# A change to a kernel

A Trainium2 kernel in Tile. Each change is traced through the code before it is run; then its result is given, and at the end why.

## The inputs

From the reference program:

~~~python
kernel_name = 'mk_prb_d1_jaxref_r4_c800f6'
_drawn_inputs = setup_inputs
def setup_inputs(seed: int=0):
    np.random.seed(seed)
    _w = jnp.asarray
    def _L0_attn_setup():
        import jax, jax.numpy as jnp
        import numpy as np
        B, S, D = (2, 512, 256)
        N_HEADS, N_KV_HEADS = (16, 4)
        HEAD_DIM = D // N_HEADS
        KV_GROUPS = N_HEADS // N_KV_HEADS
        ROPE_BASE = 10000.0
        def _apply_rope(t, cos, sin):
            t1, t2 = jnp.split(t, 2, axis=-1)
            return jnp.concatenate([t1 * cos - t2 * sin, t1 * sin + t2 * cos], axis=-1)
        key = jax.random.key(seed)
        ks = jax.random.split(key, 5)
        s = 0.02
        return {'x': jax.random.normal(ks[0], (B, S, D), dtype=jnp.float32), 'wq': jax.random.normal(ks[1], (D, D), dtype=jnp.float32) * s, 'wk': jax.random.normal(ks[2], (D, N_KV_HEADS * HEAD_DIM), dtype=jnp.float32) * s, 'wv': jax.random.normal(ks[3], (D, N_KV_HEADS * HEAD_DIM), dtype=jnp.float32) * s, 'wo': jax.random.normal(ks[4], (D, D), dtype=jnp.float32) * s}
    _L0_attn_in = _L0_attn_setup()
    def _L0_ffn_setup():
        import jax, jax.numpy as jnp
        import numpy as np
        B, N, D = (4, 512, 256)
        SPARSITY = 0.01
        key = jax.random.key(seed)
        k1, k2, k3 = jax.random.split(key, 3)
        x = jax.random.normal(k1, (B, N, D), dtype=jnp.float32)
        spatial = jax.random.normal(k2, (D, D), dtype=jnp.float32) * 0.02
        freq = jnp.fft.fft(spatial, axis=-1)
        k = int(D * SPARSITY)
        mag = jnp.abs(freq)
        kth = jax.lax.top_k(mag, k)[0][:, -1:]
        w_sparse = jnp.where(mag >= kth, freq, 0.0 + 0j)
        bias = jax.random.normal(k3, (D,), dtype=jnp.float32) * 0.01
        return {'x': x, 'w_freq_real': jnp.real(w_sparse).astype(jnp.float32), 'w_freq_imag': jnp.imag(w_sparse).astype(jnp.float32), 'bias': bias}
    _L0_ffn_in = _L0_ffn_setup()
    _d = {'L0_attn_x': _L0_attn_in['x'], 'L0_attn_wq': _L0_attn_in['wq'], 'L0_attn_wk': _L0_attn_in['wk'], 'L0_attn_wv': _L0_attn_in['wv'], 'L0_attn_wo': _L0_attn_in['wo'], 'L0_ffn_w_freq_real': _L0_ffn_in['w_freq_real'], 'L0_ffn_w_freq_imag': _L0_ffn_in['w_freq_imag'], 'L0_ffn_bias': _L0_ffn_in['bias']}
    _x0 = _d['L0_attn_x']
    _d['L0_attn_x'] = jax.random.normal(jax.random.fold_in(jax.random.key(seed), 1), (2, 2048, 256), dtype=_x0.dtype)
    del _x0
    return _d
def setup_inputs(seed=0):
    import zlib
    import numpy as np
    out = dict(_drawn_inputs(seed))
    spreads = {}
    factors = {'L0_attn_wq': 8.0,
     'L0_attn_wk': 8.0,
     'L0_attn_wv': 8.0,
     'L0_attn_wo': 8.0,
     'L0_ffn_bias': 27.383}
    for name, (base, spread) in spreads.items():
        noise = np.random.default_rng([zlib.crc32(name.encode()), seed]).standard_normal(out[name].shape)
        drawn = base * np.exp(spread * noise) if base else spread * noise
        out[name] = jnp.asarray(drawn.astype(out[name].dtype))
    for name, factor in factors.items():
        out[name] = (out[name] * factor).astype(out[name].dtype)
    return out
~~~

## The kernel

This version passes the check below.

~~~python
from contextlib import ExitStack
import numpy as np
import concourse.bass as bass
import concourse.tile as tile
from concourse import mybir
from concourse.masks import make_identity
from concourse._compat import with_exitstack
F32 = mybir.dt.float32
BF16 = mybir.dt.bfloat16
AF = mybir.ActivationFunctionType
ALU = mybir.AluOpType
AX = mybir.AxisListType
PSUM = bass.MemoryType.PSUM
P = 128
EPS = 1e-5
NEG = -1e30
@with_exitstack
def tile_attn_plus_spectral_ffn(
    ctx: ExitStack,
    tc: tile.TileContext,
    x: bass.AP,
    wq: bass.AP,
    wk: bass.AP,
    wv: bass.AP,
    wo: bass.AP,
    w_re: bass.AP,
    w_im: bass.AP,
    bias: bass.AP,
    rope: bass.AP,
    dft: bass.AP,
    out: bass.AP,
):
    nc = tc.nc
    _, S, D = x.shape
    B = x.shape[0]
    DH = 16
    HALF = DH // 2
    NKV = wk.shape[1] // DH
    NH = D // DH
    NG = NH // NKV
    KVD = NKV * DH
    QD = 32
    SB = 512
    NI = SB // P
    NJ = S // SB
    NK = D // P
    SCALE = DH ** -0.5
    NC = NK + 1
    HP = P // 2
    QPART = "hhmhmlm"
    KPART = "hmhlmhl"
    KC = DH * len(QPART)
    KA = KC + 3
    blocks = [(b, j) for j in range(NJ) for b in range(B)]
    NB = len(blocks)
    at_block = {bj: n for n, bj in enumerate(blocks)}
    const = ctx.enter_context(tc.tile_pool(name="const", bufs=1))
    work = ctx.enter_context(tc.tile_pool(name="work", bufs=1))
    ps_st = ctx.enter_context(tc.tile_pool(name="ps_st", bufs=3, space=PSUM))
    ps_s = ctx.enter_context(tc.tile_pool(name="ps_s", bufs=2, space=PSUM))
    ps_av = ctx.enter_context(tc.tile_pool(name="ps_av", bufs=1, space=PSUM))
    def pair_bank(name, dt=F32):
        return ps_s.tile([P, 2, SB * 4 // mybir.dt.size(dt)], dt, tag="s", name=name)
    order = ctx.enter_context(tc.manual_schedule())
    def block_rows(n):
        b, j = blocks[n]
        return x[b, j * SB : (j + 1) * SB, :].rearrange("(i p) d -> p i d", p=P)
    xt = {}
    def load_x(n):
        xt[n] = work.tile([P, NI, D], F32, tag="xt", bufs=2, name=f"xt{n}")
        nc.sync.dma_start(out=xt[n], in_=block_rows(n))
    load_x(0)
    wk_sb = const.tile([P, NK, KVD], F32, name="wk_sb")
    nc.scalar.dma_start(out=wk_sb, in_=wk.rearrange("(c p) n -> p c n", p=P))
    wq_sb = const.tile([P, NK, D], F32, name="wq_sb")
    nc.scalar.dma_start(out=wq_sb, in_=wq.rearrange("(c p) n -> p c n", p=P))
    trig = const.tile([P, S // P, 3, HALF], F32, name="trig")
    nc.sync.dma_start(out=trig, in_=rope.rearrange("p (t k d) -> p t k d", k=3, d=HALF))
    wv_sb = const.tile([P, NK, KVD], F32, name="wv_sb")
    nc.scalar.dma_start(out=wv_sb, in_=wv.rearrange("(c p) n -> p c n", p=P))
    load_x(1)
    ident = const.tile([P, P], F32, name="ident")
    make_identity(nc, ident)
    neg_half = const.tile([P, NI], F32, name="neg_half")
    nc.gpsimd.memset(neg_half, -0.5)
    spec = {}
    for name, src, tag, bufs in (
        ("wre", w_re, "att", 2), ("dc", dft[0], "att", 2),
        ("wim", w_im, "attT", 1), ("ds", dft[1], "avs", 2),
    ):
        spec[name] = work.tile([P, NK, D], F32, tag=tag, bufs=bufs, name=name)
        nc.gpsimd.dma_start(out=spec[name], in_=src.rearrange("(c p) n -> p c n", p=P))
    wo_sb = const.tile([P, NK, D], F32, name="wo_sb")
    nc.gpsimd.dma_start(out=wo_sb, in_=wo.rearrange("(c p) n -> p c n", p=P))
    bias_sb = const.tile([P, D], F32, name="bias_sb")
    nc.gpsimd.dma_start(out=bias_sb, in_=bias.partition_broadcast(P))
    ident_h = const.tile([P, P], BF16, name="ident_h")
    nc.vector.tensor_copy(ident_h, ident)
    masks = []
    for name, sign in (("mask", 1), ("mask_t", -1)):
        m = const.tile([P, P], BF16, tag=name, name=name)
        nc.gpsimd.memset(m, 0.0)
        nc.gpsimd.affine_select(
            out=m, in_=m, pattern=[[-sign, P]], compare_op=ALU.is_ge, fill=NEG, base=0,
            channel_multiplier=sign,
        )
        masks.append(m)
    mask, mask_t = masks
    rstd, shift = {}, {}
    def row_stats(n):
        mv = work.tile([P, NI, 2], F32, tag="mv", bufs=2, name=f"mv{n}")
        for i in range(NI):
            st = work.tile([P, 6], F32, tag="bn", bufs=3, name=f"bn{n}_{i}")
            nc.vector.bn_stats(st, xt[n][:, i, :])
            nc.vector.bn_aggr(mv[:, i, :], st)
        rstd[n] = work.tile([P, NI], F32, tag="rs", bufs=2, name=f"rs{n}")
        nc.gpsimd.tensor_scalar(rstd[n], mv[:, :, 1], EPS, None, ALU.add)
        nc.gpsimd.tensor_tensor(rstd[n], rstd[n], neg_half, ALU.pow)
        shift[n] = work.tile([P, NI], F32, tag="sh", bufs=2, name=f"sh{n}")
        nc.vector.scalar_tensor_tensor(
            shift[n], mv[:, :, 0], -1.0, rstd[n], ALU.mult, ALU.mult
        )
    wp = const.tile([P, NK, NC, P], F32, name="wp")
    def order_weights():
        for f in range(2):
            cols = slice(f * HP, (f + 1) * HP)
            nc.scalar.copy(
                wp[:, :, NK, cols].rearrange("p k (e h) -> p k e h", h=NKV),
                wk_sb.rearrange("p k (h e) -> p k e h", h=NKV),
            )
        for f in range(2):
            cols = slice(f * HP, (f + 1) * HP)
            for k in range(NK):
                nc.scalar.copy(
                    wp[:, k, 0:NK, cols].rearrange("p c (e h) -> p c e h", h=NKV),
                    wq_sb[:, k, :].rearrange("p (c f h e) -> p f c e h", c=NK, f=2, h=NKV)[:, f],
                )
    cs = const.tile([P, NJ, 2, SB], F32, name="cs")
    def rotary_table(j):
        ex = []
        def expand():
            for a in range(2):
                ex.append(work.tile([P, NI, P], F32, tag="raw", bufs=3, name=f"trx{j}_{a}"))
            for f in range(2):
                for a, e, k in ((0, 0, 0), (0, 1, 0), (1, 0, 2), (1, 1, 1)):
                    at = f * HP + e * QD
                    nc.vector.tensor_copy(
                        ex[a][:, :, at : at + QD].rearrange("p i (d h) -> p i d h", h=NKV),
                        trig[:, j * NI : (j + 1) * NI, k, :]
                        .unsqueeze(3)
                        .to_broadcast([P, NI, HALF, NKV]),
                    )
        def turn():
            ps = pair_bank(f"ps_tr{j}")
            for i in range(NI):
                for a in range(2):
                    nc.tensor.transpose(ps[:, a, i * P : (i + 1) * P], ex[a][:, i, :], ident)
            nc.scalar.copy(cs[:, j, :, :], ps)
        return expand, turn
    mff = const.tile([P, NK, D], F32, name="mff")
    def spectral_matrix():
        wre, wim, dc, ds_ = (spec[k] for k in ("wre", "wim", "dc", "ds"))
        neg_s = work.tile([P, NK, D], F32, tag="xr", bufs=3, name="neg_s")
        at_ = work.tile([P, NK, D], F32, tag="xr", bufs=3, name="at_")
        et_ = work.tile([P, NK, D], F32, tag="xr", bufs=3, name="et_")
        nc.gpsimd.tensor_scalar(neg_s, ds_, -1.0, None, ALU.mult)
        pieces = []
        def left(o, dst, parts):
            cols = slice(o * P, (o + 1) * P)
            ps = pair_bank(f"ps_ff{o}")[:, 0, :D]
            for a, (w, f) in enumerate(parts):
                for c in range(NK):
                    nc.tensor.matmul(
                        ps, w[:, c, cols], f[:, c, :],
                        start=(a == 0 and c == 0), stop=(a == 1 and c == NK - 1),
                    )
            nc.scalar.mul(dst[:, o, :], ps, 1.0 / D)
        def right(r):
            cols = slice(r * P, (r + 1) * P)
            ps = pair_bank(f"ps_mff{r}")[:, 0, :D]
            for a, (w, f) in enumerate(((at_, dc), (et_, neg_s))):
                for c in range(NK):
                    nc.tensor.matmul(
                        ps, w[:, c, cols], f[:, c, :],
                        start=(a == 0 and c == 0), stop=(a == 1 and c == NK - 1),
                    )
            nc.scalar.copy(mff[:, r, :], ps)
        for o in range(NK):
            pieces.append(lambda o=o: left(o, at_, ((wre, dc), (wim, ds_))))
            pieces.append(lambda o=o: left(o, et_, ((wim, dc), (wre, neg_s))))
        for r in range(NK):
            pieces.append(lambda r=r: right(r))
        return pieces
    xnT, va, kst, qst = {}, {}, {}, {}
    def project(n):
        b, j = blocks[n]
        eng = nc.vector if n == 0 else nc.gpsimd
        raw, sw, part = {}, {}, {}
        def norm():
            for i in range(NI):
                eng.tensor_scalar(
                    xt[n][:, i, :], xt[n][:, i, :], rstd[n][:, i : i + 1], shift[n][:, i : i + 1],
                    ALU.mult, ALU.add,
                )
            va[n] = const.tile([P, NI, NKV, QD], F32, tag=f"va{n}", name=f"va{n}")
            nc.gpsimd.memset(va[n], 1.0)
            kst[n] = const.tile([P, NKV, SB], BF16, tag=f"kst{n}", name=f"kst{n}")
            nc.gpsimd.memset(kst[n][96:P, :, :], 1.0)
        def transpose_x():
            xnT[n] = work.tile([P, NK, SB], F32, tag="xnT", bufs=3, name=f"xnT{n}")
            ps = pair_bank(f"ps_x{n}")
            for c in range(NK):
                for i in range(NI):
                    nc.tensor.transpose(
                        ps[:, c, i * P : (i + 1) * P], xt[n][:, i, c * P : (c + 1) * P], ident
                    )
            if n == 0:
                nc.scalar.copy(xnT[n][:, 0, :], ps[:, 0, :])
                nc.vector.tensor_copy(xnT[n][:, 1, :], ps[:, 1, :])
            else:
                nc.scalar.copy(xnT[n], ps)
        def features(c):
            ps = pair_bank(f"ps_q{n}_{c}")[:, 0, :]
            for k in range(NK):
                nc.tensor.matmul(
                    ps, wp[:, k, c, :], xnT[n][:, k, :], start=(k == 0), stop=(k == NK - 1)
                )
            raw[c] = work.tile([P, SB], F32, tag="raw", bufs=3, name=f"raw{n}_{c}")
            nc.scalar.copy(raw[c], ps)
            sw[c] = work.tile([P, SB], F32, tag="sw", bufs=3, name=f"sw{n}_{c}")
            for at in range(0, P, HP):
                one, two = slice(at, at + QD), slice(at + QD, at + HP)
                nc.sync.dma_start(out=sw[c][one, :], in_=raw[c][two, :])
                nc.sync.dma_start(out=sw[c][two, :], in_=raw[c][one, :])
        def proj_v():
            ps = pair_bank(f"ps_v{n}")[:, 0, :]
            pv = ps[:, : NI * KVD].rearrange("p (i n) -> p i n", i=NI)
            for i in range(NI):
                for k in range(NK):
                    nc.tensor.matmul(
                        pv[:, i, :], xnT[n][:, k, i * P : (i + 1) * P], wv_sb[:, k, :],
                        start=(k == 0), stop=(k == NK - 1),
                    )
            nc.scalar.copy(va[n][:, :, :, 0:DH], pv.rearrange("p i (h d) -> p i h d", d=DH))
        def queue(f):
            if n == 0:
                return (nc.scalar, nc.gpsimd)[f] if f is not None else nc.sync
            return nc.sync
        def stack(c, a_part):
            src = part[c][:, "hml".index(a_part), :]
            for a in range(len(QPART)):
                rows = slice(a * DH, (a + 1) * DH)
                if c == NK:
                    if KPART[a] == a_part:
                        queue(None).dma_start(out=kst[n][rows, :, :], in_=src[0:HP, :])
                elif QPART[a] == a_part:
                    for f in range(2):
                        q = queue(f if c == 0 else None)
                        q.dma_start(
                            out=qst[n, 2 * c + f][rows, :, :], in_=src[f * HP : (f + 1) * HP, :]
                        )
        def rotate(c):
            ra = work.tile([P, SB], F32, tag="ra", bufs=1, name=f"ra{n}_{c}")
            eng.tensor_tensor(ra, raw[c], cs[:, j, 0, :], ALU.mult)
            eng.tensor_tensor(sw[c], sw[c], cs[:, j, 1, :], ALU.mult)
            eng.tensor_tensor(raw[c], ra, sw[c], ALU.add)
        def split(c):
            if c < NK:
                for g in (2 * c, 2 * c + 1):
                    qst[n, g] = work.tile([P, NKV, SB], BF16, tag="qst", bufs=8, name=f"qst{n}_{g}")
            part[c] = work.tile([P, 3, SB], BF16, tag="part", bufs=3, name=f"part{n}_{c}")
            ra = work.tile([P, SB], F32, tag="ra", bufs=1, name=f"rb{n}_{c}")
            eng.tensor_copy(part[c][:, 0, :], raw[c])
            stack(c, "h")
            eng.tensor_tensor(ra, raw[c], part[c][:, 0, :], ALU.subtract)
            eng.tensor_copy(part[c][:, 1, :], ra)
            stack(c, "m")
            eng.tensor_tensor(part[c][:, 2, :], ra, part[c][:, 1, :], ALU.subtract)
            stack(c, "l")
        return {
            "norm": norm, "x": transpose_x, "v": proj_v,
            **{f"proj{c}": (lambda c=c: features(c)) for c in range(NC)},
            **{f"rot{c}": (lambda c=c: rotate(c)) for c in range(NC)},
            **{f"split{c}": (lambda c=c: split(c)) for c in range(NC)},
        }
    units = [(n, g) for n in range(NB) for g in range(NG)]
    def maxima(n, g):
        b, j = blocks[n]
        t = {}
        slots = []
        def row_max(i, k, pr):
            if "mx" not in t:
                t["mx"] = work.tile([P, NI, NKV, NJ], F32, tag="mx", bufs=3, name=f"mx{n}_{g}")
            wd = SB if k < j else (i + 1) * P
            ps = pair_bank(f"sm{n}_{g}_{i}_{k}_{pr}")
            for e in range(2):
                h = 2 * pr + e
                nc.tensor.matmul(
                    ps[:, e, :wd],
                    qst[n, g][0:KC, h, i * P : (i + 1) * P],
                    kst[at_block[b, k]][0:KC, h, :wd],
                    start=True, stop=(k < j),
                )
                if k == j:
                    nc.tensor.matmul(
                        ps[:, e, wd - P : wd], ident_h, mask, start=False, stop=True
                    )
            nc.vector.tensor_reduce(
                t["mx"][:, i, 2 * pr : 2 * pr + 2, k], ps[:, :, :wd], AX.X, ALU.max
            )
        def parts():
            nm = work.tile([P, NI, NKV], F32, tag="nm", bufs=2, name=f"nm{n}_{g}")
            nc.vector.tensor_reduce(
                nm, t["mx"][:, :, :, : j + 1], AX.X, ALU.max, negate=True
            )
            t["np"] = work.tile([P, NI, 3, NKV], BF16, tag="np", bufs=2, name=f"np{n}_{g}")
            nc.vector.tensor_copy(t["np"][:, :, 0, :], nm)
            nc.vector.tensor_tensor(nm, nm, t["np"][:, :, 0, :], ALU.subtract)
            nc.vector.tensor_copy(t["np"][:, :, 1, :], nm)
            nc.vector.tensor_tensor(t["np"][:, :, 2, :], nm, t["np"][:, :, 1, :], ALU.subtract)
        def spread():
            ps = pair_bank(f"ps_m{n}_{g}", BF16)
            for i in range(NI):
                nc.tensor.transpose(
                    ps[0 : 3 * NKV, 0, i * P : (i + 1) * P],
                    t["np"][:, i, :, :].rearrange("p a h -> p (a h)"),
                    ident_h,
                )
            mt = work.tile([3 * NKV, SB], BF16, tag="mt", bufs=2, name=f"mt{n}_{g}")
            nc.scalar.copy(mt, ps[0 : 3 * NKV, 0, :SB])
            nc.scalar.dma_start(out=qst[n, g][KC:KA, :, :], in_=mt)
        for i in range(NI):
            for k in range(j + 1):
                for pr in range(NKV // 2):
                    slots.append(lambda i=i, k=k, pr=pr: row_max(i, k, pr))
        return slots, parts, spread
    es, av = {}, {}
    def scores(u, t, pr):
        n, g = units[u]
        b, j = blocks[n]
        kb = kst[at_block[b, t // NI]]
        kc = (t % NI) * P
        lo = max(0, t - j * NI) * P
        es[u, t, pr] = work.tile([P, 2, SB], F32, tag="es", bufs=6, name=f"es{u}_{t}_{pr}")
        for e in range(2):
            h = 2 * pr + e
            ps = ps_st.tile([P, SB], F32, tag="st", name=f"st{u}_{t}_{h}")
            nc.tensor.matmul(
                ps[:, lo:], kb[0:KA, h, kc : kc + P], qst[n, g][0:KA, h, lo:],
                start=True, stop=(t < j * NI),
            )
            if t >= j * NI:
                nc.tensor.matmul(ps[:, lo : lo + P], ident_h, mask_t, start=False, stop=True)
            nc.scalar.activation(es[u, t, pr][:, e, lo:], ps[:, lo:], AF.Exp, scale=SCALE)
    def values(u, t):
        n, g = units[u]
        b, j = blocks[n]
        nt = (j + 1) * NI
        if t == 0:
            av[u] = ps_av.tile([P, SB], F32, tag="av", name=f"av{u}")
        lo = max(0, t - j * NI) * P
        for h in range(NKV):
            nc.tensor.matmul(
                av[u][QD * h : QD * (h + 1), lo:],
                va[at_block[b, t // NI]][:, t % NI, h, :],
                es[u, t, h // 2][:, h % 2, lo:],
                start=(t == 0), stop=(t == nt - 1),
            )
    att, attT, avs = {}, {}, {}
    def take(u):
        avs[u] = work.tile([P, SB], F32, tag="avs", bufs=2, name=f"avs{u}")
        nc.scalar.copy(avs[u], av[u])
    def divide(u):
        n, g = units[u]
        if g == 0:
            att[n] = work.tile([P, NI, NG, NKV, DH], F32, tag="att", bufs=2, name=f"att{n}")
        ps = pair_bank(f"ps_a{u}")[:, 0, :].rearrange("p (i h e) -> p i h e", i=NI, h=NKV)
        for i in range(NI):
            nc.tensor.transpose(
                ps[:, i, :, :].rearrange("p h e -> p (h e)"), avs[u][:, i * P : (i + 1) * P], ident
            )
        rc = work.tile([P, NI, NKV], F32, tag="rc", bufs=2, name=f"rc{u}")
        nc.vector.reciprocal(rc, ps[:, :, :, DH])
        nc.vector.tensor_tensor(
            att[n][:, :, g], ps[:, :, :, 0:DH],
            rc.unsqueeze(3).to_broadcast([P, NI, NKV, DH]), ALU.mult,
        )
    def turn_back(n, c):
        if c == 0:
            attT[n] = work.tile([P, NK, SB], F32, tag="attT", bufs=1, name=f"attT{n}")
        ps = pair_bank(f"ps_t{n}_{c}")[:, 0, :]
        for i in range(NI):
            nc.tensor.transpose(
                ps[:, i * P : (i + 1) * P],
                att[n][:, i, 2 * c : 2 * c + 2].rearrange("p g h e -> p (g h e)"), ident,
            )
        nc.scalar.copy(attT[n][:, c, :], ps)
    xr = {}
    def residual(n, r):
        b, j = blocks[n]
        xr[n, r] = work.tile([P, 2, D], F32, tag="xr", bufs=3, name=f"xr{n}_{r}")
        at = j * SB + 2 * r * P
        nc.sync.dma_start(
            out=xr[n, r], in_=x[b, at : at + 2 * P, :].rearrange("(i p) d -> p i d", p=P)
        )
        nc.gpsimd.tensor_tensor(
            xr[n, r], xr[n, r], bias_sb.unsqueeze(1).to_broadcast([P, 2, D]), ALU.add
        )
    def output(n, i):
        b, j = blocks[n]
        r, e = divmod(i, 2)
        po = pair_bank(f"po{n}_{i}")[:, 0, :D]
        cols = slice(i * P, (i + 1) * P)
        pairs = [(xnT[n][:, c, cols], mff[:, c, :]) for c in range(NK)]
        pairs += [(attT[n][:, c, cols], wo_sb[:, c, :]) for c in range(NK)]
        for a, (lhs, rhs) in enumerate(pairs):
            nc.tensor.matmul(po, lhs, rhs, start=(a == 0), stop=(a == len(pairs) - 1))
        nc.vector.tensor_tensor(xr[n, r][:, e, :], po, xr[n, r][:, e, :], ALU.add)
        if e == 1:
            at = j * SB + 2 * r * P
            nc.sync.dma_start(
                out=out[b, at : at + 2 * P, :].rearrange("(i p) d -> p i d", p=P), in_=xr[n, r]
            )
    LEAD = 1.3
    LAG = 2
    steps = [(u, t) for u, (n, g) in enumerate(units) for t in range((blocks[n][1] + 1) * NI)]
    first = {}
    for at, (u, t) in enumerate(steps):
        first.setdefault(u, at)
    first[len(units)] = len(steps)
    todo = {}
    def when(at, what):
        todo.setdefault(at, []).append(what)
    def step_at(units_done):
        u = min(max(units_done, 0.0), float(len(units)))
        k = min(int(u), len(units) - 1)
        return first[k] + (u - k) * (first[k + 1] - first[k])
    made = [maxima(n, g) for n, g in units]
    a_list, a_upto = [], [0]
    for u, (slots, parts, spread) in enumerate(made):
        for k, s in enumerate(slots):
            a_list.append(s)
            if u and k == 1:
                a_list.append(made[u - 1][2])
        a_list.append(parts)
        a_upto.append(len(a_list))
    a_list.append(made[-1][2])
    a_upto[-1] = len(a_list)
    def a_target(units_done):
        u = min(units_done, float(len(units)))
        k = min(int(u), len(units) - 1)
        return int(a_upto[k] + (u - k) * (a_upto[k + 1] - a_upto[k]))
    p = [project(n) for n in range(NB)]
    def run(n, *names):
        for name in names:
            p[n][name]()
    done = 0
    def run_a(upto):
        nonlocal done
        while done < upto:
            a_list[done]()
            done += 1
    K, Q0, Q1 = NK, 0, 1
    row_stats(0)
    order_weights()
    run(0, "norm")
    expand, turn = rotary_table(0)
    expand()
    run(0, "x", f"proj{K}")
    turn()
    run(0, f"proj{Q0}")
    row_stats(1)
    run(1, "norm")
    run(0, f"rot{K}", f"split{K}", f"proj{Q1}", f"rot{Q0}", f"split{Q0}", "v")
    run(0, f"rot{Q1}", f"split{Q1}")
    load_x(2)
    fill = [p[1][name] for name in ("x", f"proj{K}", f"proj{Q0}", f"proj{Q1}", "v")]
    fill.append(lambda: run(1, *[f"{w}{c}" for c in (K, Q0, Q1) for w in ("rot", "split")]))
    fill += spectral_matrix()
    fill.pop(0)()
    fill.pop(0)()
    first_a = a_target(LEAD)
    for k in range(first_a):
        run_a(k + 1)
        if k % 2 and fill:
            fill.pop(0)()
    for what in fill:
        what()
    PLAN = (
        (16, "stats"), (15, "norm"), (12, "x"), (11, f"proj{K}"), (10, f"proj{Q0}"),
        (10, f"rot{K}"), (10, f"split{K}"), (9, f"proj{Q1}"), (8, "v"), (8, f"rot{Q0}"),
        (7, f"split{Q0}"), (5, f"rot{Q1}"), (4, f"split{Q1}"),
    )
    for n in range(2, NB):
        at = int(step_at(NG * n - LEAD - 0.2))
        p[n]["stats"] = lambda n=n: row_stats(n)
        if n > 2:
            when(max(0, at - 22), lambda n=n: load_x(n))
        if n % B == 0:
            expand, turn = rotary_table(n // B)
            when(at - 18, expand)
            when(at - 15, turn)
        for ahead, name in PLAN:
            when(at - ahead, p[n][name])
    for u, (n, g) in enumerate(units):
        end = first[u + 1]
        when(end + LAG - 1, lambda u=u: take(u))
        when(end + LAG, lambda u=u: divide(u))
        if g % 2:
            when(end + LAG + 2, lambda n=n, c=g // 2: turn_back(n, c))
        if g == NG - 1:
            for r in range(NI // 2):
                when(end + LAG - 4 + r, lambda n=n, r=r: residual(n, r))
            for i in range(NI):
                when(end + LAG + 3 + i, lambda n=n, i=i: output(n, i))
    last = max(max(todo), len(steps) + LAG)
    for at in range(last + 1):
        if at < len(steps):
            u, t = steps[at]
            frac = u + (t + 1) / (first[u + 1] - first[u])
            upto = a_target(frac + LEAD)
            scores(u, t, 0)
        if 0 <= at - LAG < len(steps):
            values(*steps[at - LAG])
        if at < len(steps):
            scores(u, t, 1)
            run_a(upto)
        for what in todo.get(at, []):
            what()
_INS = [
    "L0_attn_x", "L0_attn_wq", "L0_attn_wk", "L0_attn_wv", "L0_attn_wo",
    "L0_ffn_w_freq_real", "L0_ffn_w_freq_imag", "L0_ffn_bias",
]
def _rope_table(s, half):
    freq = np.float32(1.0) / np.float32(10000.0) ** (
        np.arange(half, dtype=np.float32) / np.float32(half)
    )
    ang = (np.arange(s, dtype=np.float32)[:, None] * freq[None, :]).astype(np.float64)
    t = np.stack([np.cos(ang), np.sin(ang), -np.sin(ang)], axis=1).astype(np.float32)
    return np.ascontiguousarray(t.reshape(s // P, P, 3 * half).transpose(1, 0, 2)).reshape(P, -1)
def _dft_table(d):
    k = np.outer(np.arange(d), np.arange(d)) % d
    ang = 2.0 * np.pi * k / d
    return np.stack([np.cos(ang), np.sin(ang)]).astype(np.float32)
def kernel(**inputs):
    import concourse.bacc as _bacc
    from concourse.bass_utils import run_bass_kernel_spmd as _run
    nc = _bacc.Bacc("TRN2", target_bir_lowering=False, num_devices=1)
    arrays, args = {}, []
    def give(name, a):
        a = np.ascontiguousarray(a)
        arrays[name] = a
        args.append(nc.dram_tensor(name, a.shape, mybir.dt.from_np(a.dtype), kind="ExternalInput").ap())
    for name in _INS:
        give(f"in_{name}_dram", inputs[name])
    b, s, d = inputs["L0_attn_x"].shape
    give("rope_dram", _rope_table(s, 8))
    give("dft_dram", _dft_table(d))
    args.append(nc.dram_tensor("out_0_dram", (b, s, d), F32, kind="ExternalOutput").ap())
    with tile.TileContext(nc) as tc:
        tile_attn_plus_spectral_ffn(tc, *args)
    r = _run(nc, [arrays], core_ids=[0])
    return r.results[0]["out_0_dram"]
~~~

## The check

Each version is built for the chip and then run in the instruction-level simulator with its race detector on. The run must end, and the outputs must be finite and agree with the reference within bounds. A version can fail by a data race, a semaphore race, a deadlock, NaN or inf, wrong values, a read of memory that it has not written, or a refusal by the build. The simulator fills memory that was never written with NaN and refuses most reads of bytes that still belong to an earlier tile. Tile gives a tile its slot at its first write; tiles of one tag take their slots in the order in which the code first writes them, while other ready work may be reordered; a deadlock over slots is found when the kernel is built.

## Change 1, to the kernel above

~~~diff
--- before.py
+++ after.py
@@ -59,8 +59,8 @@
     ps_st = ctx.enter_context(tc.tile_pool(name="ps_st", bufs=3, space=PSUM))
     ps_s = ctx.enter_context(tc.tile_pool(name="ps_s", bufs=2, space=PSUM))
     ps_av = ctx.enter_context(tc.tile_pool(name="ps_av", bufs=1, space=PSUM))
-    def pair_bank(name, dt=F32):
-        return ps_s.tile([P, 2, SB * 4 // mybir.dt.size(dt)], dt, tag="s", name=name)
+    def bank(name, dt=F32):
+        return ps_st.tile([P, SB * 4 // mybir.dt.size(dt)], dt, tag="st", name=name)
     order = ctx.enter_context(tc.manual_schedule())
     def block_rows(n):
         b, j = blocks[n]
@@ -96,16 +96,18 @@
     nc.gpsimd.dma_start(out=bias_sb, in_=bias.partition_broadcast(P))
     ident_h = const.tile([P, P], BF16, name="ident_h")
     nc.vector.tensor_copy(ident_h, ident)
-    masks = []
-    for name, sign in (("mask", 1), ("mask_t", -1)):
-        m = const.tile([P, P], BF16, tag=name, name=name)
-        nc.gpsimd.memset(m, 0.0)
-        nc.gpsimd.affine_select(
-            out=m, in_=m, pattern=[[-sign, P]], compare_op=ALU.is_ge, fill=NEG, base=0,
-            channel_multiplier=sign,
+    mask = const.tile([P, P], BF16, name="mask")
+    nc.gpsimd.memset(mask, 0.0)
+    nc.gpsimd.affine_select(
+        out=mask, in_=mask, pattern=[[-1, P]], compare_op=ALU.is_ge, fill=NEG, base=0,
+        channel_multiplier=1,
+    )
+    swap = const.tile([P, P], F32, name="swap")
+    for e in range(2):
+        nc.vector.tensor_copy(
+            swap.rearrange("p (a e q) -> p a e q", e=2, q=QD)[:, :, e, :],
+            ident.rearrange("p (a e q) -> p a e q", e=2, q=QD)[:, :, 1 - e, :],
         )
-        masks.append(m)
-    mask, mask_t = masks
     rstd, shift = {}, {}
     def row_stats(n):
         mv = work.tile([P, NI, 2], F32, tag="mv", bufs=2, name=f"mv{n}")
@@ -151,11 +153,11 @@
                         .to_broadcast([P, NI, HALF, NKV]),
                     )
         def turn():
-            ps = pair_bank(f"ps_tr{j}")
-            for i in range(NI):
-                for a in range(2):
-                    nc.tensor.transpose(ps[:, a, i * P : (i + 1) * P], ex[a][:, i, :], ident)
-            nc.scalar.copy(cs[:, j, :, :], ps)
+            for a in range(2):
+                ps = bank(f"ps_tr{j}_{a}")
+                for i in range(NI):
+                    nc.tensor.transpose(ps[:, i * P : (i + 1) * P], ex[a][:, i, :], ident)
+                nc.scalar.copy(cs[:, j, a, :], ps)
         return expand, turn
     mff = const.tile([P, NK, D], F32, name="mff")
     def spectral_matrix():
@@ -167,7 +169,7 @@
         pieces = []
         def left(o, dst, parts):
             cols = slice(o * P, (o + 1) * P)
-            ps = pair_bank(f"ps_ff{o}")[:, 0, :D]
+            ps = bank(f"ps_ff{o}")[:, :D]
             for a, (w, f) in enumerate(parts):
                 for c in range(NK):
                     nc.tensor.matmul(
@@ -177,7 +179,7 @@
             nc.scalar.mul(dst[:, o, :], ps, 1.0 / D)
         def right(r):
             cols = slice(r * P, (r + 1) * P)
-            ps = pair_bank(f"ps_mff{r}")[:, 0, :D]
+            ps = bank(f"ps_mff{r}")[:, :D]
             for a, (w, f) in enumerate(((at_, dc), (et_, neg_s))):
                 for c in range(NK):
                     nc.tensor.matmul(
@@ -195,45 +197,53 @@
     def project(n):
         b, j = blocks[n]
         eng = nc.vector if n == 0 else nc.gpsimd
-        raw, sw, part = {}, {}, {}
+        raw, sw, swp, part = {}, {}, {}, {}
+        def ones():
+            e = nc.vector if n < 2 else nc.gpsimd
+            va[n] = const.tile([P, NI, NKV, QD], F32, tag=f"va{n}", name=f"va{n}")
+            e.memset(va[n], 1.0)
+            kst[n] = const.tile([P, NKV, SB], BF16, tag=f"kst{n}", name=f"kst{n}")
+            for h in range(NKV):
+                e.memset(kst[n][96:P, h, :], 1.0)
         def norm():
             for i in range(NI):
                 eng.tensor_scalar(
                     xt[n][:, i, :], xt[n][:, i, :], rstd[n][:, i : i + 1], shift[n][:, i : i + 1],
                     ALU.mult, ALU.add,
                 )
-            va[n] = const.tile([P, NI, NKV, QD], F32, tag=f"va{n}", name=f"va{n}")
-            nc.gpsimd.memset(va[n], 1.0)
-            kst[n] = const.tile([P, NKV, SB], BF16, tag=f"kst{n}", name=f"kst{n}")
-            nc.gpsimd.memset(kst[n][96:P, :, :], 1.0)
         def transpose_x():
             xnT[n] = work.tile([P, NK, SB], F32, tag="xnT", bufs=3, name=f"xnT{n}")
-            ps = pair_bank(f"ps_x{n}")
             for c in range(NK):
+                ps = bank(f"ps_x{n}_{c}")
                 for i in range(NI):
                     nc.tensor.transpose(
-                        ps[:, c, i * P : (i + 1) * P], xt[n][:, i, c * P : (c + 1) * P], ident
-                    )
-            if n == 0:
-                nc.scalar.copy(xnT[n][:, 0, :], ps[:, 0, :])
-                nc.vector.tensor_copy(xnT[n][:, 1, :], ps[:, 1, :])
-            else:
-                nc.scalar.copy(xnT[n], ps)
+                        ps[:, i * P : (i + 1) * P], xt[n][:, i, c * P : (c + 1) * P], ident
+                    )
+                nc.scalar.copy(xnT[n][:, c, :], ps)
         def features(c):
-            ps = pair_bank(f"ps_q{n}_{c}")[:, 0, :]
+            ps = bank(f"ps_q{n}_{c}")
             for k in range(NK):
                 nc.tensor.matmul(
                     ps, wp[:, k, c, :], xnT[n][:, k, :], start=(k == 0), stop=(k == NK - 1)
                 )
             raw[c] = work.tile([P, SB], F32, tag="raw", bufs=3, name=f"raw{n}_{c}")
             nc.scalar.copy(raw[c], ps)
+        def other_half(c):
             sw[c] = work.tile([P, SB], F32, tag="sw", bufs=3, name=f"sw{n}_{c}")
+            if n < 2:
+                ps = bank(f"ps_sw{n}_{c}")
+                nc.tensor.matmul(ps, swap, raw[c], start=True, stop=True)
+                if n == 0:
+                    swp[c] = ps
+                else:
+                    nc.scalar.copy(sw[c], ps)
+                return
             for at in range(0, P, HP):
                 one, two = slice(at, at + QD), slice(at + QD, at + HP)
                 nc.sync.dma_start(out=sw[c][one, :], in_=raw[c][two, :])
                 nc.sync.dma_start(out=sw[c][two, :], in_=raw[c][one, :])
         def proj_v():
-            ps = pair_bank(f"ps_v{n}")[:, 0, :]
+            ps = bank(f"ps_v{n}")
             pv = ps[:, : NI * KVD].rearrange("p (i n) -> p i n", i=NI)
             for i in range(NI):
                 for k in range(NK):
@@ -242,9 +252,13 @@
                         start=(k == 0), stop=(k == NK - 1),
                     )
             nc.scalar.copy(va[n][:, :, :, 0:DH], pv.rearrange("p i (h d) -> p i h d", d=DH))
-        def queue(f):
-            if n == 0:
-                return (nc.scalar, nc.gpsimd)[f] if f is not None else nc.sync
+        turn = []
+        def queue(g):
+            if n == 0 and g == 1:
+                return nc.gpsimd
+            if n == 0 and g < 1:
+                turn.append(g)
+                return (nc.sync, nc.scalar)[len(turn) % 2]
             return nc.sync
         def stack(c, a_part):
             src = part[c][:, "hml".index(a_part), :]
@@ -252,17 +266,15 @@
                 rows = slice(a * DH, (a + 1) * DH)
                 if c == NK:
                     if KPART[a] == a_part:
-                        queue(None).dma_start(out=kst[n][rows, :, :], in_=src[0:HP, :])
+                        queue(-1).dma_start(out=kst[n][rows, :, :], in_=src[0:HP, :])
                 elif QPART[a] == a_part:
-                    for f in range(2):
-                        q = queue(f if c == 0 else None)
-                        q.dma_start(
-                            out=qst[n, 2 * c + f][rows, :, :], in_=src[f * HP : (f + 1) * HP, :]
-                        )
+                    for g in (2 * c, 2 * c + 1):
+                        at = g % 2 * HP
+                        queue(g).dma_start(out=qst[n, g][rows, :, :], in_=src[at : at + HP, :])
         def rotate(c):
             ra = work.tile([P, SB], F32, tag="ra", bufs=1, name=f"ra{n}_{c}")
             eng.tensor_tensor(ra, raw[c], cs[:, j, 0, :], ALU.mult)
-            eng.tensor_tensor(sw[c], sw[c], cs[:, j, 1, :], ALU.mult)
+            eng.tensor_tensor(sw[c], swp.get(c, sw[c]), cs[:, j, 1, :], ALU.mult)
             eng.tensor_tensor(raw[c], ra, sw[c], ALU.add)
         def split(c):
             if c < NK:
@@ -278,7 +290,8 @@
             eng.tensor_tensor(part[c][:, 2, :], ra, part[c][:, 1, :], ALU.subtract)
             stack(c, "l")
         return {
-            "norm": norm, "x": transpose_x, "v": proj_v,
+            "ones": ones, "norm": norm, "x": transpose_x, "v": proj_v,
+            **{f"swap{c}": (lambda c=c: other_half(c)) for c in range(NC)},
             **{f"proj{c}": (lambda c=c: features(c)) for c in range(NC)},
             **{f"rot{c}": (lambda c=c: rotate(c)) for c in range(NC)},
             **{f"split{c}": (lambda c=c: split(c)) for c in range(NC)},
@@ -287,27 +300,36 @@
     def maxima(n, g):
         b, j = blocks[n]
         t = {}
-        slots = []
+        slots, slots_done = [], []
         def row_max(i, k, pr):
-            if "mx" not in t:
-                t["mx"] = work.tile([P, NI, NKV, NJ], F32, tag="mx", bufs=3, name=f"mx{n}_{g}")
             wd = SB if k < j else (i + 1) * P
-            ps = pair_bank(f"sm{n}_{g}_{i}_{k}_{pr}")
-            for e in range(2):
+            ps = []
+            def head(e):
+                if e == 0:
+                    if not slots_done:
+                        t["mx"] = work.tile(
+                            [P, NI, NKV, NJ], F32, tag="mx", bufs=3, name=f"mx{n}_{g}"
+                        )
+                    slots_done.append(1)
+                    ps.append(
+                        ps_s.tile([P, 2, SB], F32, tag="s", name=f"sm{n}_{g}_{i}_{k}_{pr}")
+                    )
                 h = 2 * pr + e
                 nc.tensor.matmul(
-                    ps[:, e, :wd],
+                    ps[0][:, e, :wd],
                     qst[n, g][0:KC, h, i * P : (i + 1) * P],
                     kst[at_block[b, k]][0:KC, h, :wd],
                     start=True, stop=(k < j),
                 )
                 if k == j:
                     nc.tensor.matmul(
-                        ps[:, e, wd - P : wd], ident_h, mask, start=False, stop=True
-                    )
-            nc.vector.tensor_reduce(
-                t["mx"][:, i, 2 * pr : 2 * pr + 2, k], ps[:, :, :wd], AX.X, ALU.max
-            )
+                        ps[0][:, e, wd - P : wd], ident_h, mask, start=False, stop=True
+                    )
+                if e == 1:
+                    nc.vector.tensor_reduce(
+                        t["mx"][:, i, 2 * pr : 2 * pr + 2, k], ps[0][:, :, :wd], AX.X, ALU.max
+                    )
+            return [lambda: head(0), lambda: head(1)]
         def parts():
             nm = work.tile([P, NI, NKV], F32, tag="nm", bufs=2, name=f"nm{n}_{g}")
             nc.vector.tensor_reduce(
@@ -319,39 +341,42 @@
             nc.vector.tensor_copy(t["np"][:, :, 1, :], nm)
             nc.vector.tensor_tensor(t["np"][:, :, 2, :], nm, t["np"][:, :, 1, :], ALU.subtract)
         def spread():
-            ps = pair_bank(f"ps_m{n}_{g}", BF16)
+            ps = bank(f"ps_m{n}_{g}", BF16)
             for i in range(NI):
                 nc.tensor.transpose(
-                    ps[0 : 3 * NKV, 0, i * P : (i + 1) * P],
+                    ps[0 : 3 * NKV, i * P : (i + 1) * P],
                     t["np"][:, i, :, :].rearrange("p a h -> p (a h)"),
                     ident_h,
                 )
             mt = work.tile([3 * NKV, SB], BF16, tag="mt", bufs=2, name=f"mt{n}_{g}")
-            nc.scalar.copy(mt, ps[0 : 3 * NKV, 0, :SB])
+            nc.scalar.copy(mt, ps[0 : 3 * NKV, :SB])
             nc.scalar.dma_start(out=qst[n, g][KC:KA, :, :], in_=mt)
         for i in range(NI):
             for k in range(j + 1):
                 for pr in range(NKV // 2):
-                    slots.append(lambda i=i, k=k, pr=pr: row_max(i, k, pr))
+                    slots.append(row_max(i, k, pr))
         return slots, parts, spread
     es, av = {}, {}
-    def scores(u, t, pr):
+    def scores(u, t, h):
         n, g = units[u]
         b, j = blocks[n]
         kb = kst[at_block[b, t // NI]]
         kc = (t % NI) * P
         lo = max(0, t - j * NI) * P
-        es[u, t, pr] = work.tile([P, 2, SB], F32, tag="es", bufs=6, name=f"es{u}_{t}_{pr}")
-        for e in range(2):
-            h = 2 * pr + e
-            ps = ps_st.tile([P, SB], F32, tag="st", name=f"st{u}_{t}_{h}")
-            nc.tensor.matmul(
-                ps[:, lo:], kb[0:KA, h, kc : kc + P], qst[n, g][0:KA, h, lo:],
-                start=True, stop=(t < j * NI),
+        pr, e = divmod(h, 2)
+        if e == 0:
+            es[u, t, pr] = work.tile([P, 2, SB], F32, tag="es", bufs=6, name=f"es{u}_{t}_{pr}")
+        ps = ps_st.tile([P, SB], F32, tag="st", name=f"st{u}_{t}_{h}")
+        nc.tensor.matmul(
+            ps[:, lo:], kb[0:KA, h, kc : kc + P], qst[n, g][0:KA, h, lo:], start=True, stop=True
+        )
+        nc.scalar.activation(es[u, t, pr][:, e, lo:], ps[:, lo:], AF.Exp, scale=SCALE)
+        if e == 1 and t >= j * NI:
+            nc.gpsimd.affine_select(
+                out=es[u, t, pr][:, :, lo : lo + P], in_=es[u, t, pr][:, :, lo : lo + P],
+                pattern=[[0, 2], [1, P]], compare_op=ALU.is_ge, fill=0.0, base=0,
+                channel_multiplier=-1,
             )
-            if t >= j * NI:
-                nc.tensor.matmul(ps[:, lo : lo + P], ident_h, mask_t, start=False, stop=True)
-            nc.scalar.activation(es[u, t, pr][:, e, lo:], ps[:, lo:], AF.Exp, scale=SCALE)
     def values(u, t):
         n, g = units[u]
         b, j = blocks[n]
@@ -374,7 +399,7 @@
         n, g = units[u]
         if g == 0:
             att[n] = work.tile([P, NI, NG, NKV, DH], F32, tag="att", bufs=2, name=f"att{n}")
-        ps = pair_bank(f"ps_a{u}")[:, 0, :].rearrange("p (i h e) -> p i h e", i=NI, h=NKV)
+        ps = bank(f"ps_a{u}").rearrange("p (i h e) -> p i h e", i=NI, h=NKV)
         for i in range(NI):
             nc.tensor.transpose(
                 ps[:, i, :, :].rearrange("p h e -> p (h e)"), avs[u][:, i * P : (i + 1) * P], ident
@@ -388,7 +413,7 @@
     def turn_back(n, c):
         if c == 0:
             attT[n] = work.tile([P, NK, SB], F32, tag="attT", bufs=1, name=f"attT{n}")
-        ps = pair_bank(f"ps_t{n}_{c}")[:, 0, :]
+        ps = bank(f"ps_t{n}_{c}")
         for i in range(NI):
             nc.tensor.transpose(
                 ps[:, i * P : (i + 1) * P],
@@ -406,23 +431,25 @@
         nc.gpsimd.tensor_tensor(
             xr[n, r], xr[n, r], bias_sb.unsqueeze(1).to_broadcast([P, 2, D]), ALU.add
         )
-    def output(n, i):
+    def output(n, i, terms):
         b, j = blocks[n]
         r, e = divmod(i, 2)
-        po = pair_bank(f"po{n}_{i}")[:, 0, :D]
+        po = bank(f"po{n}_{i}_{terms[0]}")[:, :D]
         cols = slice(i * P, (i + 1) * P)
         pairs = [(xnT[n][:, c, cols], mff[:, c, :]) for c in range(NK)]
-        pairs += [(attT[n][:, c, cols], wo_sb[:, c, :]) for c in range(NK)]
-        for a, (lhs, rhs) in enumerate(pairs):
-            nc.tensor.matmul(po, lhs, rhs, start=(a == 0), stop=(a == len(pairs) - 1))
+        if NK in terms or NK + 1 in terms:
+            pairs += [(attT[n][:, c, cols], wo_sb[:, c, :]) for c in range(NK)]
+        for a in terms:
+            nc.tensor.matmul(po, *pairs[a], start=(a == terms[0]), stop=(a == terms[-1]))
         nc.vector.tensor_tensor(xr[n, r][:, e, :], po, xr[n, r][:, e, :], ALU.add)
-        if e == 1:
+        if terms[-1] == 2 * NK - 1 and (e == 1 or n == NB - 1):
             at = j * SB + 2 * r * P
-            nc.sync.dma_start(
-                out=out[b, at : at + 2 * P, :].rearrange("(i p) d -> p i d", p=P), in_=xr[n, r]
-            )
-    LEAD = 1.3
+            to = out[b, at : at + 2 * P, :].rearrange("(i p) d -> p i d", p=P)
+            one = slice(e, 2) if n == NB - 1 else slice(0, 2)
+            nc.sync.dma_start(out=to[:, one, :], in_=xr[n, r][:, one, :])
     LAG = 2
+    AHEAD = (3, 5, 5, 5)
+    RATE = 2.2
     steps = [(u, t) for u, (n, g) in enumerate(units) for t in range((blocks[n][1] + 1) * NI)]
     first = {}
     for at, (u, t) in enumerate(steps):
@@ -430,37 +457,54 @@
     first[len(units)] = len(steps)
     todo = {}
     def when(at, what):
-        todo.setdefault(at, []).append(what)
-    def step_at(units_done):
-        u = min(max(units_done, 0.0), float(len(units)))
-        k = min(int(u), len(units) - 1)
-        return first[k] + (u - k) * (first[k + 1] - first[k])
+        todo.setdefault(max(0, at), []).append(what)
     made = [maxima(n, g) for n, g in units]
-    a_list, a_upto = [], [0]
+    a_list, a_from = [], []
     for u, (slots, parts, spread) in enumerate(made):
-        for k, s in enumerate(slots):
-            a_list.append(s)
-            if u and k == 1:
-                a_list.append(made[u - 1][2])
-        a_list.append(parts)
-        a_upto.append(len(a_list))
-    a_list.append(made[-1][2])
-    a_upto[-1] = len(a_list)
-    def a_target(units_done):
-        u = min(units_done, float(len(units)))
-        k = min(int(u), len(units) - 1)
-        return int(a_upto[k] + (u - k) * (a_upto[k + 1] - a_upto[k]))
+        a_from.append(len(a_list))
+        for k, (one, two) in enumerate(slots):
+            then = []
+            if u and k == 2:
+                then.append(made[u - 1][2])
+            if k == len(slots) - 1:
+                then.append(parts)
+                if u == len(units) - 1:
+                    then.append(spread)
+            a_list.append((one, two, then))
+    a_from.append(len(a_list))
+    due = [0.0] * (len(steps) + 1)
+    for u in range(len(units)):
+        at = max(0, first[u] - AHEAD[blocks[units[u][0]][1]])
+        due[at] = max(due[at], a_from[u + 1])
+    due[0] = max(due[0], a_from[1] + 6)
+    due[len(steps)] = len(a_list)
+    for at in range(len(steps) - 1, -1, -1):
+        due[at] = max(due[at], due[at + 1] - RATE)
+    for at in range(len(steps)):
+        due[at + 1] = max(due[at], due[at + 1])
+    due = [int(d) for d in due]
+    done = 0
+    half = False
+    def a_half():
+        nonlocal done, half
+        one, two, then = a_list[done]
+        if half:
+            two()
+            done += 1
+            for what in then:
+                what()
+        else:
+            one()
+        half = not half
+    def run_a(upto):
+        while done < upto:
+            a_half()
     p = [project(n) for n in range(NB)]
     def run(n, *names):
         for name in names:
             p[n][name]()
-    done = 0
-    def run_a(upto):
-        nonlocal done
-        while done < upto:
-            a_list[done]()
-            done += 1
     K, Q0, Q1 = NK, 0, 1
+    run(0, "ones")
     row_stats(0)
     order_weights()
     run(0, "norm")
@@ -468,38 +512,37 @@
     expand()
     run(0, "x", f"proj{K}")
     turn()
-    run(0, f"proj{Q0}")
+    run(0, f"swap{K}", f"proj{Q0}")
     row_stats(1)
-    run(1, "norm")
-    run(0, f"rot{K}", f"split{K}", f"proj{Q1}", f"rot{Q0}", f"split{Q0}", "v")
+    run(0, f"rot{K}", f"swap{Q0}", f"split{K}")
+    run(1, "ones", "norm")
+    run(0, f"proj{Q1}", f"rot{Q0}", f"split{Q0}", f"swap{Q1}", "v")
+    run(1, "x", f"proj{K}", f"swap{K}")
     run(0, f"rot{Q1}", f"split{Q1}")
     load_x(2)
-    fill = [p[1][name] for name in ("x", f"proj{K}", f"proj{Q0}", f"proj{Q1}", "v")]
-    fill.append(lambda: run(1, *[f"{w}{c}" for c in (K, Q0, Q1) for w in ("rot", "split")]))
-    fill += spectral_matrix()
-    fill.pop(0)()
-    fill.pop(0)()
-    first_a = a_target(LEAD)
-    for k in range(first_a):
-        run_a(k + 1)
-        if k % 2 and fill:
-            fill.pop(0)()
-    for what in fill:
-        what()
+    run(1, f"rot{K}", f"split{K}", f"proj{Q0}", f"swap{Q0}", f"rot{Q0}", f"split{Q0}")
+    run_a(a_from[1])
+    run(1, f"proj{Q1}", "v", f"swap{Q1}")
+    run_a(due[0])
+    when(2, p[1][f"rot{Q1}"])
+    when(4, p[1][f"split{Q1}"])
+    for k, piece in enumerate(spectral_matrix()):
+        when(k + 1, piece)
     PLAN = (
-        (16, "stats"), (15, "norm"), (12, "x"), (11, f"proj{K}"), (10, f"proj{Q0}"),
-        (10, f"rot{K}"), (10, f"split{K}"), (9, f"proj{Q1}"), (8, "v"), (8, f"rot{Q0}"),
-        (7, f"split{Q0}"), (5, f"rot{Q1}"), (4, f"split{Q1}"),
+        (18, "stats"), (17, "norm"), (17, "ones"), (14, "x"), (13, f"proj{K}"), (13, f"swap{K}"),
+        (12, f"proj{Q0}"), (12, f"swap{Q0}"), (11, f"proj{Q1}"), (11, f"swap{Q1}"), (10, "v"),
+        (11, f"rot{K}"), (11, f"split{K}"), (9, f"rot{Q0}"), (8, f"split{Q0}"), (6, f"rot{Q1}"),
+        (5, f"split{Q1}"),
     )
     for n in range(2, NB):
-        at = int(step_at(NG * n - LEAD - 0.2))
+        at = next(k for k, d in enumerate(due) if d >= a_from[NG * n])
         p[n]["stats"] = lambda n=n: row_stats(n)
         if n > 2:
-            when(max(0, at - 22), lambda n=n: load_x(n))
+            when(at - 24, lambda n=n: load_x(n))
         if n % B == 0:
             expand, turn = rotary_table(n // B)
-            when(at - 18, expand)
-            when(at - 15, turn)
+            when(at - 20, expand)
+            when(at - 17, turn)
         for ahead, name in PLAN:
             when(at - ahead, p[n][name])
     for u, (n, g) in enumerate(units):
@@ -510,21 +553,28 @@
             when(end + LAG + 2, lambda n=n, c=g // 2: turn_back(n, c))
         if g == NG - 1:
             for r in range(NI // 2):
-                when(end + LAG - 4 + r, lambda n=n, r=r: residual(n, r))
+                when(end - (12 if n == NB - 1 else 4) + r, lambda n=n, r=r: residual(n, r))
+            whole = tuple(range(2 * NK))
             for i in range(NI):
-                when(end + LAG + 3 + i, lambda n=n, i=i: output(n, i))
+                if n < NB - 1:
+                    when(end + LAG + 3 + i, lambda n=n, i=i: output(n, i, whole))
+                else:
+                    when(end - 8 + i, lambda n=n, i=i: output(n, i, whole[:-1]))
+                    when(end + LAG + 3, lambda n=n, i=i: output(n, i, whole[-1:]))
     last = max(max(todo), len(steps) + LAG)
     for at in range(last + 1):
         if at < len(steps):
-            u, t = steps[at]
-            frac = u + (t + 1) / (first[u + 1] - first[u])
-            upto = a_target(frac + LEAD)
-            scores(u, t, 0)
-        if 0 <= at - LAG < len(steps):
+            upto = due[at + 1]
+            extra = upto - done
+            for h in range(NKV):
+                scores(*steps[at], h)
+                if extra > h // 2:
+                    a_half()
+                if h == 1 and at >= LAG:
+                    values(*steps[at - LAG])
+            run_a(upto)
+        elif at - LAG < len(steps):
             values(*steps[at - LAG])
-        if at < len(steps):
-            scores(u, t, 1)
-            run_a(upto)
         for what in todo.get(at, []):
             what()
 _INS = [
~~~

### Trace

1. Hunks in order.
 - `pair_bank` (tag "s") becomes `bank`: one-bank tiles of tag "st" in `ps_st`, 3 slots.
 - `mask_t` goes; an F32 `swap` [128,128] comes, written by VectorE.
 - `turn`, `left`, `right`, `transpose_x`, `features`, `proj_v`, `spread`, `divide`, `turn_back` and `output` move to `bank`.
 - `ones` takes the memsets of `va`/`kst` out of `norm`.
 - `other_half`: for n<2 the half swap is a matmul; for n=0 it stays in PSUM (`swp`).
 - `queue`: other DMA queues for n=0.
 - `row_max` becomes two halves; `scores` is per head, masked after Exp by `affine_select` on `es`.
 - `output` takes `terms`; the last block is in two parts.
 - A new schedule: `due`, `a_half`, PLAN; spectral pieces move to steps 1..6.

2. PSUM space and operands. "st" is 3×2 KiB, "s" is 2 slots of `[P, 2, SB]` F32 = 4 banks, "av" is 1: 8 banks in all. The BF16 bank is `[P, 1024]` = 2 KiB. Every matmul output is at most 512 fp32 columns, one bank, as the Trainium skill's PSUM page requires. Space holds.

3. SBUF in bytes per partition. const: wk 512, wq 2048, trig 1536, wv 512, ident 512, neg_half 32, wo 2048, bias 1024, ident_h 256, mask 256, swap 512, wp 3072, cs 16384, mff 2048, va 16384, kst 32768: 79904. work: xt 8192, raw 6144, xr 6144, xnT 12288, sw 6144, qst 32768, part 9216, ra 2048, mx 768, mt 2048, es 24576, avs 4096, att 8192, attT 4096, small tiles about 736: 127456. The sum is 207360 of about 212992, so it fits, and the change adds only 256.

4. Is `swap` the right permutation? Partition p = 64a+32e+q; column (a,e,q) takes `ident` column (a,1-e,q). The matrix is symmetric, so `lhsT.T @ raw` exchanges rows 0..31 with 32..63 and 64..95 with 96..127, the pairs that the DMAs exchange. For n=0 `swp.get(c, sw[c])` gives VectorE one PSUM input and `cs` in SBUF, which is legal. For n=1 `eng` is GpSimd, which cannot touch PSUM; there `nc.scalar.copy(sw[c], ps)` fills SBUF and `swp` is empty. Legal both ways.

5. Can `swp` starve the three "st" slots? `swap{K}` holds one across `proj{Q0}` until `rot{K}`; `swap{Q0}` across `proj{Q1}` until `rot{Q0}`. `swap{Q1}` is held across `v`, x (two banks), `proj{K}` and `swap{K}` of block 1, five tiles, until `rot{Q1}`. Two slots remain, and each of those five is emptied by a ScalarE copy written immediately after it, so a free slot comes round before the next. Slots are taken from a free pool at first write, so no fixed rotation ties x's second bank to `swp`. No cycle.

6. Tag "sw" around that place: first writes are sw0_K, sw0_Q0, sw1_K (the copy), sw0_Q1 (in `rot{Q1}`). The fourth needs sw0_K, finished in `rot{K}`. sw1_Q0 then needs sw0_Q0, finished; sw1_Q1 needs sw1_K, finished by `rot{K}` of block 1, which precedes it. "raw": `expand` at step 0 needs two slots while raw1_Q1 lives until step 4; raw1_K and raw1_Q0 are already split. It closes at three.

7. `ones` before its readers: block 0 first of all, block 1 before its "x", later blocks at at-17 against `v` at at-10 and `split{K}` at at-11. The KPART rows 96..111 are overwritten by the DMAs afterwards; rows 112..114 stay 1.

8. Mask after Exp: value = q - p, kept when at least 0, so key p ≤ query q survives, which is what `mask_t` did. It runs at e == 1, when both halves `lo:` of `es` are written. Could a future key give inf before the select? Weights at 0.16 give q and k a spread near 2.56, so a scaled score spreads about 6.5. Row 0, with a single allowed key, may differ by some 50 to 60 in the worst case; fp32 Exp overflows past 88. Finite.

9. Does `spread` come before `scores` of its unit? It runs after slot k == 2 of the next unit, so `due[first[u]]` must reach a_from[u+1]+3. u=0: `due[0]` = 14 against 11. u=1, step 4: due[5]=24 gives int(21.8)=21 against 19. u=8, step 32: due[35]=96 gives 89 against 83. u=15, step 88: due[91]=216 gives 209 against 195. For j=3 the next unit's +32 at first+11 leaves +7 at first. The last unit runs `spread` with `parts`. Order holds.

10. `a_half`: extra=1 runs two halves, extra=2 four, and the rest goes to `run_a`, so each step ends with `half` False. Indices stop at len(a_list). "s" has one open tile at a time in code order.

11. `qst` (8 slots): at for n=2 is 20 (80-2.2·7=64.6). `split{Q1}` falls at step 15 and needs qst0_2 and qst0_3, the latter last read by unit 3 in step 15 itself; `todo` runs after those scores. n=3: at=51, split at 43 and 46, with block 1 ended at 31. n=4: at=81, with block 2 ended at 63. Block 1's own `split{Q1}` at step 4 precedes slot 48.

12. Spec tiles: pieces run at steps 1..6. att0 is written in `divide(0)` at step 6; `wre` is done at step 4. avs0 at step 5 has a free slot and `ds` was read by `neg_s` in the prologue. attT0 comes at 12, residual at 12, outputs from 21 after `mff`. `es`: a tile reuses the slot of step at-3, read by `values` one step before. Closed.

13. The last block's `output`: terms (0,1,2) at end-8+i need attT chunk 0, written at end-28, and `xr` from end-12. Term 3 follows `turn_back` at end+4. `one = slice(e, 2)` for e=0 stores both halves, the second still partial. Does that leave a wrong or racing output? VectorE's add into `xr[:, 1, :]` must wait for that DMA's read, meaning its completion semaphore; at the full count the data has landed, by the Trainium skill's DMA page. The e=1 store then waits on that add, so it lands later with the full value. Redundant, yet ordered.

14. Weighing: no certain fault was found. The riskiest new access is the PSUM-held `swp` of `swap{Q1}`, closed by the ScalarE copies that free the other two slots; next are the double store, closed by the add between, and Exp before masking, closed by magnitude. The forecast is that the version passes.

Verdict before the run: it passes the check (chance of passing: 83 in 100).

### Result

The version passed the check. It also gave the right result on a Trainium2 chip.

## Why change 1 passed

A near version deadlocked:

~~~text
DeadlockException: Deadlock detected!
Tile att0_936 (needed by I-944, InstTensorTensor from kernel.py::409) is waiting for a slot of tag 'att' of pool 'work' (bufs=2); all of that tag's slots are held by dc_93, wre_91.
Tile sm1_0_2_0_1_977 (needed by I-978, InstMatmult from kernel.py::318) is waiting for a slot of tag 's' of pool 'ps_s' (bufs=2); all of that tag's slots are held by sm1_0_1_0_1_949, sm1_0_2_0_0_967.
If the tiles on a line above must be live at the same time, raise bufs= for their tag or give some of them another tag.
  line 610, in kernel: with tile.TileContext(nc) as tc:
~~~

From that version to this one:

~~~diff
--- before.py
+++ after.py
@@ -528,5 +528,5 @@
     when(4, p[1][f"split{Q1}"])
     for k, piece in enumerate(spectral_matrix()):
-        when(2 * k + 1, piece)
+        when(k + 1, piece)
     PLAN = (
         (18, "stats"), (17, "norm"), (17, "ones"), (14, "x"), (13, f"proj{K}"), (13, f"swap{K}"),
~~~

The tight place is tag "att", `bufs=2`. Both slots start with `wre` and `dc`, and `divide(0)` first writes att0 at step 6 (`end + LAG` = 4 + 2). One slot must be free by then.

`when(k + 1, piece)` puts the four `left` pieces at steps 1 to 4 and the two `right` pieces at 5 and 6. The last reader of `wre`, the fourth `left`, is therefore written before att0. The step-6 `right` is also written before `divide(0)`, because it was registered first. In the kernel before the change, the `fill` list ran every piece before the step loop.

With `when(2 * k + 1, piece)` the pieces fall at 1, 3, 5, 7, 9, 11, so `wre` is read at step 7 and `dc` up to 11. The message shows att0 (I-944) waiting on `dc_93, wre_91`, and sm1_0_2_0_1 waiting on two tiles numbered after att0. The likely cycle: their VectorE reductions queue behind I-944, and the blocked I-978 stands ahead of the `left` matmuls on TensorE that would free `wre`. That VectorE and TensorE keep the written order comes from `tc.manual_schedule()` in the kernel; the slot rule comes from the message and the code. Tile found it while building, so that version gives no program.

The trace in hindsight. The forecast was right. Step 12 decided it: "wre is done at step 4", with att0 first written at step 6. Step 14 ranked `swp` as riskiest, while the near version broke at tag "att".

Step 9 has false numbers, because it left out unit 8's demand of 80 at step 27. "`due[0]` = 14" is 20 (80 - 59.4 = 20.6). "due[5]=24 gives int(21.8)=21" is 31 for due[5] (31.6) and 29 for due[4] (29.4). The margins for u=0 and u=1 are larger than stated, so its conclusion stands.

Step 12 names only `neg_s` as a reader of `ds`, but the two `at_` pieces also read it, at steps 1 and 3. The conclusion holds, because avs0 at step 5 takes the other slot of tag "avs" and avs1 comes only at step 9.

Step 8's bound of "50 to 60" was an estimate; the pass settles finiteness for the tested inputs only. The pass also settles the doubts over `swp` slots and the double store.

To carry over. When work that still reads a tile is moved into a step schedule, compare its last reading step with the first write of the next tile of that tag. Check too which in-order queues stand between the two.
